# A change to a kernel

A Trainium2 kernel in raw Bass. Each change is traced through the code before it is run; then its result is given, and at the end why.

## The inputs

From the reference program:

~~~python
kernel_name = 'mk_macaron_d1_jaxref_r8_8325b7'
~~~

The reference program's inputs, by name, type and shape:

~~~text
L0_attn_x: float32 [32, 256, 128]
L0_attn_A_log: float32 [128, 16]
L0_attn_B_param: float32 [128, 16]
L0_attn_C_param: float32 [128, 16]
L0_attn_log_dt: float32 [128]
L0_attn_in_w: float32 [256, 128]
L0_attn_in_b: float32 [256]
L0_attn_out_w: float32 [128, 128]
L0_attn_out_b: float32 [128]
L0_attn_ln_g: float32 [128]
L0_attn_ln_b: float32 [128]
L0_ffn_gamma_x: float32 [128]
L0_ffn_gamma_slot: float32 [128]
L0_ffn_slot_embeds: float32 [8, 64, 128]
L0_ffn_w1: float32 [128, 512]
L0_ffn_w2: float32 [512, 128]
~~~

## The kernel

This version passes the check below. Parts that the changes do not touch are left out, as marked.

~~~python
import math
from contextlib import ExitStack
import concourse.bass as bass
from concourse import mybir
F32 = mybir.dt.float32
F32R = mybir.dt.float32r
F16 = mybir.dt.float16
BF16 = mybir.dt.bfloat16
ALU = mybir.AluOpType
ACT = mybir.ActivationFunctionType
AX = mybir.AxisListType.X
P = 128
LN_EPS = 1e-5
RMS_EPS = 1e-12
LOG_A_MIN = math.log(1e-8)
DT_MIN, DT_MAX = 1e-4, 1.0
CLIP = 10.0
HALF = 4096.0
WIDE = 32768.0
def macaron_kernel(nc, x_in, A_log, B_param, C_param, log_dt, in_w, in_b, out_w, out_b,
                   ln_g, ln_b, gamma_x, gamma_slot, slot_embeds, w1, w2, out):
    NB, SEQ, D = x_in.shape
    TT = SEQ // P
    NT = NB * TT
    NS = A_log.shape[1]
    SLOTS = slot_embeds.shape[0] * slot_embeds.shape[1]
    ST = SLOTS // P
    HID = w1.shape[1]
    HT = HID // P
    assert D == P and TT == 2 and ST == 4 and HT == 4 and NB % 2 == 0
    CH = 8
    NCH = D // CH
    RING = 6
    LAG0 = SEQ // 2 - 1
    KP = 384
    XCH = 8
    XB = NB // XCH
    x_dram = x_in.rearrange("b (h p) d -> p (b h) d", p=P)
    out_dram = out.rearrange("b (h p) d -> p (b h) d", p=P)
    resp_dram = nc.dram_tensor("resp_dram", [D, 2, KP], F16, kind="Internal")
    ctx = ExitStack()
    with ctx:
        def sb(name, shape, dt=F32, where=ctx):
            return where.enter_context(nc.sbuf_tensor(name, shape, dt))
        def psum(name, shape):
            return ctx.enter_context(nc.psum_tensor(name, shape, F32))
        def sem(name):
            return ctx.enter_context(nc.semaphore(name))
        x = sb("x", [P, NT, D])
        ident = sb("ident", [P, P])
# ... lines 51 to 80 left out
        upd = sb("upd", [P, TT, D])
        sig = sb("sig", [P, TT, D])
        rsig = sb("rsig", [P, TT, D])
        xn = sb("xn", [P, 2, TT, D + 1], F32)
        xTh = sb("xTh", [P, 2, SEQ], F32R)
        xTl = sb("xTl", [P, 2, SEQ], F32R)
        E_c = sb("E_c", [P, TT, SLOTS], F32)
        E_d = sb("E_d", [P, TT, SLOTS], F32)
        E_cTh = sb("E_cTh", [P, 2, ST, SEQ], F16)
        E_cTl = sb("E_cTl", [P, 2, ST, SEQ], F16)
        slots_n = sb("slots_n", [P, ST, D], F32)
        sTh = sb("sTh", [P, SLOTS], F32R)
        sTl = sb("sTl", [P, SLOTS], F32R)
        hT = sb("hT", [P, HT, SLOTS], F32)
        proch = sb("proch", [P, ST, D], F16)
        procl = sb("procl", [P, ST, D], F16)
        cscale = sb("cscale", [P, 1])
        colmax = sb("colmax", [P, ST], F32)
        ncolmax = sb("ncolmax", [P, ST], BF16)
        rowmax = sb("rowmax", [P, TT], F32)
        nrowmax = sb("nrowmax", [P, TT], F32)
        rowsum = sb("rowsum", [P, 2, TT], F32)
        rrow = sb("rrow", [P, TT], F32)
        hrrow = sb("hrrow", [P, 2, TT], F32)
        rslot = sb("rslot", [P, 2, 2], F32)
        setup = ExitStack()
        raw_w1 = sb("raw_w1", [P, HID], F32, setup)
        raw_se = sb("raw_se", [P, ST, D], F32, setup)
        raw_in = sb("raw_in", [P, 2, D], F32, setup)
# ... lines 110 to 156 left out
        oscale = sb("oscale", [P, 1], F32, setup)
        brep = sb("brep", [P, 2 * D], F32, setup)
        setup.close()
        toep = sb("toep", [P, RING, CH, 2, SEQ], F16)
        res, resb, yg, updc = xc, xm, mT[:, SEQ:].rearrange("p (h d) -> p h d", h=TT), sig
        bankL = psum("bankL", [P, TT, SLOTS])
        bankT = psum("bankT", [P, 2, 512])
        bankH = psum("bankH", [P, 2, 512])
        bankM = psum("bankM", [P, 2, 512])
        LT = bankT[:, :, :].rearrange("p a (s t) -> p (a s) t", t=SEQ)
        SC = 130
        slot_ps = bankH[:, :, 0:2 * SC].rearrange("p a (s c) -> p a s c", c=SC)
        w_se, w_g, w_w1, w_w2, w_ssm, w_io = (sem(n) for n in ("w_se", "w_g", "w_w1", "w_w2", "w_ssm", "w_io"))
        x_in_s = [sem(f"x_in{c}") for c in range(XCH)]
        consts = sem("consts")
        dve_seq = sem("dve_seq")
        pool_seq = sem("pool_seq")
        se_sum, se_floor, se_scale, se_row = (sem(n) for n in ("se_sum", "se_floor", "se_scale", "se_row"))
        seT_ps, se_s, w1h_s, w1_s = (sem(n) for n in ("seT_ps", "se_s", "w1h_s", "w1_s"))
        wsum_s, bound_ps, b2_s, rb_s, w2_s = (sem(n) for n in ("wsum_s", "bound_ps", "b2_s", "rb_s", "w2_s"))
        bias_s, ones_s, rstd_s, EcTh_s, proch_s = (sem(n) for n in ("bias_s", "ones_s", "rstd_s", "EcTh_s", "proch_s"))
        n2_s, nrm_s, in_row, inT_ps, mix_set = (sem(n) for n in ("n2_s", "nrm_s", "in_row", "inT_ps", "mix_set"))
        ssm_exp, logA_s, powers_s, cbs_s = (sem(n) for n in ("ssm_exp", "logA_s", "powers_s", "cbs_s"))
        resp_s = sem("resp_s")
        resp_out = sem("resp_out")
        toep_s = [sem(f"toep{c}") for c in range(RING)]
        bn_s, mv_s, var_s, scale_s = (sem(n) for n in ("bn_s", "mv_s", "var_s", "scale_s"))
        mbn_s, mag_s, mvar_s = (sem(n) for n in ("mbn_s", "mag_s", "mvar_s"))
        xn_s, xT_ps, xTh_s, xT_s = (sem(n) for n in ("xn_s", "xT_ps", "xTh_s", "xT_s"))
        LT_ps, L_ps, Ld_ps = (sem(n) for n in ("LT_ps", "L_ps", "Ld_ps"))
        cmax_s, ncmax_s, rmax_s, nrmax_s = (sem(n) for n in ("cmax_s", "ncmax_s", "rmax_s", "nrmax_s"))
        Ec_s, Ed_s, EcT_ps, EcT_s = (sem(n) for n in ("Ec_s", "Ed_s", "EcT_ps", "EcT_s"))
        rrow_s, hrrow_s = sem("rrow_s"), sem("hrrow_s")
        slots_ps, rslot_s, slots_s = (sem(n) for n in ("slots_ps", "rslot_s", "slots_s"))
        sT_ps, sTh_s, sT_s = (sem(n) for n in ("sT_ps", "sTh_s", "sT_s"))
        h_ps, gelu_s, proc_ps, proc_s = (sem(n) for n in ("h_ps", "gelu_s", "proc_ps", "proc_s"))
        out_ps, x_s = sem("out_ps"), sem("x_s")
        mscale_s, xc_s, xm_s, mT_ps, mT_s = (sem(n) for n in ("mscale_s", "xc_s", "xm_s", "mT_ps", "mT_s"))
        uz_ps, e_s, zc_s, uh_s, u_s = (sem(n) for n in ("uz_ps", "e_s", "zc_s", "uh_s", "u_s"))
# ... lines 196 to 201 left out
        def steps(eng, body, first, loop_from, loop_to, last):
            for i in range(first, loop_from):
                body(i, i % 2, lambda k, i=i: 0 <= i + k < NB)
            with eng.Fori(0, (loop_to - loop_from) // 2, 1) as j:
                for p in range(2):
                    body(j * 2 + (loop_from + p), (loop_from + p) % 2, lambda k: True)
            for i in range(loop_to, last + 1):
                body(i, i % 2, lambda k, i=i: 0 <= i + k < NB)
        def h_bank(k):
            return (bankH[:, 0, :], bankH[:, 1, :], bankM[:, 0, :], bankH[:, 0, :])[k]
        def i_is(i, n):
            return type(i) is int and i == n
        def tile(t, n=1):
            return x[:, bass.ds(t, n), :]
        FFN1 = dict(first=-3, loop_from=3, loop_to=NB - 3, last=NB + 2)
        FFN2 = dict(first=-4, loop_from=2, loop_to=NB - 4, last=NB - 1)
        CONV_ROUNDS = NCH // RING
        def split3(eng, out_ap, ah, al, bh, bl, stop=True, start=True):
            eng.matmul(out_ap, ah, bh, start=start, stop=False)
            eng.matmul(out_ap, ah, bl, start=False, stop=False)
            return eng.matmul(out_ap, al, bh, start=False, stop=stop)
        def toeplitz(s, c, part, lag):
            return toep[:, s, c, part, lag:lag + P]
        def u_part(part, b):
            v = u[:, :, part, :].rearrange("p c (h b) -> p h c b", h=2)
            return v[:, :, :, bass.ds(b, 1)].rearrange("p h c o -> p h (c o)")
        u32 = u[:, :, :, :].rearrange("p c s n -> p (c s n)").bitcast(F32).rearrange("p (c n) -> p c n", n=2 * NB)
        def y_of(c, n):
            return u32[:, bass.ds(c, n), :]
        def conv_bank(s):
            b = (bankH, bankM, bankL)[s // 2]
            return b[:, s % 2, :].rearrange("p (c n) -> p c n", n=2 * NB)
        def conv_rounds(eng, chunk):
            with eng.Fori(0, CONV_ROUNDS, 1) as j:
                for s in range(RING):
                    chunk(j * RING + s, s, j)
            for s in range(NCH - CONV_ROUNDS * RING):
                chunk(CONV_ROUNDS * RING + s, s, CONV_ROUNDS)
        @block.sync
        def _(sp):
            sp.dma_start(raw_se[:, :, :], slot_embeds.rearrange("e t d -> (e t) d")
                         .rearrange("(s p) d -> p s d", p=P)).then_inc(w_se, 16)
            for c in range(XCH):
# ... lines 245 to 252 left out
                if c == 1:
                    sp.dma_start(raw_in[:, :, :], in_w.rearrange("(r p) d -> p r d", p=P)).then_inc(w_io, 16)
                    for r in range(2):
                        sp.dma_start(inb[:, r:r + 1], in_b[r * P:(r + 1) * P].rearrange("(p o) -> p o", o=1))\
                          .then_inc(w_io, 16)
                    sp.dma_start(grow[:, :], ln_g.partition_broadcast(P)).then_inc(w_io, 16)
                    sp.dma_start(brow[:, :], ln_b.partition_broadcast(P)).then_inc(w_io, 16)
                    sp.dma_start(raw_out[:, :], out_w).then_inc(w_io, 16)
                    sp.dma_start(obias[:, :], out_b.partition_broadcast(P)).then_inc(w_io, 16)
            sp.wait_ge(resp_s, 4)
            sp.dma_start(resp_dram[:, :, :], respp[:, :, :]).then_inc(resp_out, 16)
            sp.wait_ge(resp_out, 16)
            sp.wait_ge(mix_set, 1)
            for c in range(NCH):
                s = c % RING
                if c >= RING:
                    sp.wait_ge(conv_ps, c - RING + 1)
                for part in range(2):
                    src = bass.AP(resp_dram, c * CH * 2 * KP + part * KP,
                                  [[1, P], [2 * KP, CH], [1, SEQ]])
                    sp.dma_start(toep[:, s, :, part, :], src).then_inc(toep_s[s], 16)
            with sp.Fori(0, NB // 2, 1) as j:
                sp.wait_ge(x_s, j * 2 + (NB + 2))
                sp.dma_start(out_dram[:, bass.ds(j * 4, 4), :], x[:, bass.ds(j * 4, 4), :]).then_inc(stored, 16)
            sp.wait_ge(stored, 16 * (NB // 2))
        @block.gpsimd
        def _(pool):
            pool.memset(ident[:, :], 0.0).then_inc(consts, 1)
            pool.memset(identb[:, :], 0.0).then_inc(consts, 1)
            pool.memset(flip[:, :], 0.0).then_inc(consts, 1)
            pool.wait_ge(consts, 3)
            for m in (ident, identb):
                pool.affine_select(out=m[:, :], in_=m[:, :], compare_op=ALU.not_equal, fill=1.0, base=0,
                                   pattern=[[-1, P]], channel_multiplier=1).then_inc(consts, 1)
            pool.affine_select(out=flip[:, :], in_=flip[:, :], compare_op=ALU.not_equal, fill=1.0, base=1 - P,
                               pattern=[[1, P]], channel_multiplier=1).then_inc(consts, 1)
            pool.iota(lags[:, :], pattern=[[1, SEQ]], base=0, channel_multiplier=0,
                      allow_small_or_imprecise_dtypes=True).then_inc(consts, 1)
            pool.memset(mhalf[:, :], -0.5).then_inc(consts, 1)
            pool.memset(half[:, :], 0.5).then_inc(consts, 1)
            pool.memset(mone[:, :], -1.0).then_inc(consts, 1)
            pool.wait_ge(consts, 10)
            count = [0]
            def link(ins):
                count[0] += 1
                ins.then_inc(pool_seq, 1)
                pool.wait_ge(pool_seq, count[0])
# ... lines 300 to 303 left out
            link(pool.tensor_scalar(logA[:, :], expA[:, :], dt[:, 0:1], -1.0, ALU.mult, ALU.mult))
            pool.tensor_scalar(logA[:, :], logA[:, :], LOG_A_MIN, 0.0, ALU.max, ALU.min).then_inc(logA_s, 1)
            def gains():
                link(pool.tensor_tensor(cb[:, :], Bp[:, :], Cp[:, :], ALU.mult))
# ... lines 308 to 318 left out
            def response(q):
                n = NS // 2
                pool.wait_ge(powers_s, (q + 1) * n)
                mine = powers[:, q * n:(q + 1) * n, :]
                link(pool.tensor_tensor(mine, mine, cb[:, q * n:(q + 1) * n].unsqueeze(2).to_broadcast([P, n, SEQ]),
                                        ALU.mult))
                while n > 1:
                    n //= 2
                    link(pool.tensor_tensor(mine[:, 0:n, :], mine[:, 0:n, :], mine[:, n:2 * n, :], ALU.add))
                if q == 1:
                    link(pool.tensor_tensor(resp[:, :], powers[:, 0, :], powers[:, NS // 2, :], ALU.add))
            def response_parts():
                pool.memset(respp[:, :, 0:LAG0], 0.0).then_inc(resp_s, 1)
                pool.memset(respp[:, :, LAG0 + SEQ:KP], 0.0).then_inc(resp_s, 1)
                pool.tensor_copy(respp[:, 0, LAG0:LAG0 + SEQ], resp[:, :]).then_inc(resp_s, 1)
                pool.wait_ge(resp_s, 3)
                pool.tensor_tensor(respp[:, 1, LAG0:LAG0 + SEQ], resp[:, :], respp[:, 0, LAG0:LAG0 + SEQ],
                                   ALU.subtract).then_inc(resp_s, 1)
            def centred(dst, b, done, value):
                t = b * TT
                pool.tensor_tensor(dst, tile(t, TT), nmean[:, bass.ds(t, TT)].unsqueeze(2).to_broadcast([P, TT, D]),
                                   ALU.add).then_inc(done, 1)
                pool.wait_ge(done, value)
            def ffn_scale(base, i, par, has):
                if has(3):
                    pool.wait_ge(var_s, i + (base + 4))
                    pool.tensor_tensor(scale_x[:, 1 - par, :], floor_var[:, 1 - par, :], mhalf[:, 0:TT], ALU.pow)\
                        .then_inc(scale_s, 1)
            def body1(i, par, has):
                if has(-2):
                    pool.wait_ge(mscale_s, i - 1)
                    if has(-3):
                        pool.wait_ge(mT_ps, i - 2)
                    centred(xc[:, :, :], i - 2, xc_s, i - 1)
                    pool.tensor_tensor(xm[:, :, :], xc[:, :, :], mix_scale[:, par, :].unsqueeze(2).to_broadcast([P, TT, D]),
                                       ALU.mult).then_inc(xm_s, 1)
                ffn_scale(0, i, par, has)
                if has(-1):
                    pool.wait_ge(mvar_s, 2 * i)
                    pool.tensor_tensor(mix_scale[:, 1 - par, :], mix_var[:, 0, 1 - par, :], mhalf[:, 0:TT],
                                       ALU.pow).then_inc(mscale_s, 1)
                    pool.tensor_tensor(rstd[:, bass.ds((i - 1) * TT, TT)], mix_var[:, 1, 1 - par, :], mhalf[:, 0:TT],
                                       ALU.pow).then_inc(rstd_s, 1)
                if i_is(i, -2):
                    gains()
                if i_is(i, -1):
                    pool.wait_ge(b2_s, 1)
                    pool.tensor_tensor(rb[:, :], b2[:, :], mhalf[:, 0:1], ALU.pow).then_inc(rb_s, 1)
                if i_is(i, 0):
                    pool.wait_ge(n2_s, 1)
                    pool.tensor_tensor(nrm[:, :], n2[:, :], mhalf[:, 0:1], ALU.pow).then_inc(nrm_s, 1)
                for q in range(2):
                    if i_is(i, q):
                        response(q)
                if i_is(i, 2):
                    response_parts()
            def residual(i, has):
                c = i + 4
                if has(3):
                    pool.wait_ge(upd_s, c)
                centred(res[:, :, :], c, rc_s, i + 5)
                pool.tensor_tensor(res2[:, :, :], res[:, :, :],
                                   rstd[:, bass.ds(c * TT, TT)].unsqueeze(2).to_broadcast([P, TT, D]),
                                   ALU.mult).then_inc(res_s, 1)
                pool.wait_ge(res_s, i + 5)
                pool.tensor_tensor(resb[:, :, :], res2[:, :, :], obias[:, :].unsqueeze(1).to_broadcast([P, TT, D]),
                                   ALU.add).then_inc(resb_s, 1)
            def body2(i, par, has):
                if i_is(i, -4):
# ... lines 388 to 397 left out
                    if not i_is(i, -4):
                        residual(i, has)
                ffn_scale(NB, i, par, has)
            steps(pool, body1, **FFN1)
            pool.wait_ge(mT_ps, NB)
            pool.wait_ge(rstd_s, NB)
            steps(pool, body2, **FFN2)
        @block.scalar
        def _(act):
# ... lines 407 to 426 left out
            def second_half(base, i):
                act.wait_ge(sT_ps, i + (base + 1))
                act.activation(sTh[:, :], bankM[:, 0, :], ACT.Copy).then_inc(sTh_s, 1)
                for k in range(HT):
                    act.wait_ge(h_ps, i * HT + (base * HT + k + 1))
                    act.activation(hT[:, k, :], h_bank(k), ACT.Gelu).then_inc(gelu_s, 1)
            def combine_weights(base, i, nxt):
                act.wait_ge(nrmax_s, i + (base + 2))
                for t in range(TT):
                    act.activation(E_c[:, t, :], bankL[:, t, :], ACT.Exp, bias=nrowmax[:, t:t + 1],
                                   accum_out=rowsum[:, nxt, t:t + 1]).then_inc(Ec_s, 1)
            def parts(base, i, nxt, has):
                if has(0):
                    act.wait_ge(proc_ps, i + (base + 1))
                    act.activation(proch[:, :, :].rearrange("p s d -> p (s d)"), bankH[:, 1, :], ACT.Copy)\
                       .then_inc(proch_s, 1)
                if has(1):
                    act.wait_ge(Ld_ps, i + (base + 2))
                    act.activation(E_d[:, :, :], bankL[:, :, :], ACT.Exp).then_inc(Ed_s, 1)
                    act.wait_ge(EcT_ps, i + (base + 2))
                    act.activation(E_cTh[:, nxt, :, :], LT, ACT.Copy, scale=HALF).then_inc(EcTh_s, 1)
            def body1(i, par, has):
                if has(0):
                    second_half(0, i)
                if has(1):
                    combine_weights(0, i, 1 - par)
                if has(-2):
                    act.wait_ge(mT_ps, i - 1)
                    act.activation(mT[:, :], bankH[:, 0, :], ACT.Copy).then_inc(mT_s, 1)
                parts(0, i, 1 - par, has)
                if has(-2):
                    uz = bankM[:, 0, :].rearrange("p (h r c) -> p h r c", h=2, r=2)
                    act.wait_ge(uz_ps, i - 1)
                    act.activation(u_part(0, i - 2), uz[:, :, 0, :], ACT.Copy).then_inc(uh_s, 1)
                    if has(-3):
                        act.wait_ge(e1_s, i - 2)
                    act.activation(sig[:, :, :], uz[:, :, 1, :], ACT.Exp, scale=-1.0).then_inc(e_s, 1)
                    act.activation(z[:, :, bass.ds(i - 2, 1), :].rearrange("p h o c -> p h (o c)"), uz[:, :, 1, :],
                                   ACT.Copy).then_inc(zc_s, 1)
            def body2(i, par, has):
                if has(0):
                    second_half(NB, i)
                if has(1):
                    combine_weights(NB, i, 1 - par)
                if has(4):
                    act.wait_ge(ygT_ps, i + 5)
                    act.activation(mT[:, 0:SEQ], bankH[:, 0, 0:SEQ], ACT.Copy).then_inc(ygT_s, 1)
                parts(NB, i, 1 - par, has)
            steps(act, body1, **FFN1)
            act.sem_inc(y_s, RING)
            def take_y(c, s, j):
                act.wait_ge(conv_ps, c + 1)
                act.activation(y_of(c * CH, CH), conv_bank(s), ACT.Copy).then_inc(y_s, 1)
# ... lines 480 to 482 left out
        def _(dve):
            count = [0]
            def link(ins):
                count[0] += 1
                ins.then_inc(dve_seq, 1)
                dve.wait_ge(dve_seq, count[0])
            for h in range(2):
                e = dve.memset(xn[:, h, :, D:D + 1], 1.0)
            dve.memset(ones[:, :], 1.0).then_inc(ones_s, 1)
            link(dve.memset(brep[:, 0:P], 0.0))
            link(dve.memset(brep[0:1, 0:P], 1.0))
# ... lines 494 to 498 left out
            dve.tensor_tensor(se_n[:, :, :], raw_se[:, :, :],
                              gslot[:, :].unsqueeze(1).to_broadcast([P, ST, D]), ALU.mult).then_inc(se_row, 1)
            dve.wait_ge(se_sum, 1)
            dve.tensor_scalar(ms[:, :], ss[:, :], 1.0 / D, RMS_EPS * RMS_EPS / D, ALU.mult, ALU.max).then_inc(se_floor, 1)
            def slots_scale():
                dve.wait_ge(se_row, 1)
                dve.wait_ge(se_scale, 1)
                for s in range(ST):
                    e = dve.tensor_scalar(se_n[:, s, :], se_n[:, s, :], sef[:, s:s + 1], None, ALU.mult)
                e.then_inc(se_row, 1)
            def slots_parts():
                dve.wait_ge(seT_ps, 1)
                link(dve.tensor_copy(seh[:, :], bankH[:, 0, :]))
                dve.tensor_tensor(sel[:, :], bankH[:, 0, :], seh[:, :].bitcast(F32), ALU.subtract).then_inc(se_s, 1)
            def w1_parts():
                dve.wait_ge(w_w1, 32)
                dve.wait_ge(w1h_s, 1)
                link(dve.tensor_scalar(w1g[:, :], raw_w1[:, :], gxcol[:, 0:1], None, ALU.mult))
                dve.tensor_tensor(w1l[:, :], w1g[:, :], w1h[:, :].bitcast(F32), ALU.subtract).then_inc(w1_s, 1)
            def in_rows():
                dve.wait_ge(w_io, 112)
                link(dve.tensor_tensor(inw[:, :, :], raw_in[:, :, :],
                                       brow[:, :].unsqueeze(1).to_broadcast([P, 2, D]), ALU.mult))
                link(dve.reduce_sum(bias[:, :], inw[:, :, :], AX))
                link(dve.tensor_tensor(bias[:, :], bias[:, :], inb[:, :], ALU.add))
                link(dve.tensor_tensor(inw[:, :, :], raw_in[:, :, :],
                                       grow[:, :].unsqueeze(1).to_broadcast([P, 2, D]), ALU.mult))
                link(dve.tensor_tensor(insq[:, 0, :], inw[:, 0, :], inw[:, 0, :], ALU.mult))
                link(dve.reduce_sum(n2[:, :], insq[:, 0, :], AX))
                dve.tensor_scalar(n2[:, :], n2[:, :], float(D) * 1.01, 1e-30, ALU.mult, ALU.max).then_inc(n2_s, 1)
# ... lines 529 to 541 left out
            def in_parts():
                dve.wait_ge(inT_ps, 1)
                link(dve.tensor_copy(brep[:, :], bankH[:, 0, 0:2 * D]))
                dve.tensor_copy(inT[:, :], bankM[:, 0, 0:2 * D])
                dve.tensor_scalar(outT[:, :], bankM[:, 0, 2 * D:3 * D], oscale[:, 0:1], None, ALU.mult)\
                   .then_inc(bias_s, 1)
            def bias_parts():
                link(dve.tensor_copy(binh[:, :], brep[:, :]))
                link(dve.tensor_tensor(brep[:, :], brep[:, :], binh[:, :].bitcast(F32), ALU.subtract))
                dve.tensor_copy(binh[64:P, :], brep[64:P, :]).then_inc(mix_set, 1)
            def proc_bound():
                dve.wait_ge(bound_ps, 1)
                link(dve.reduce_max(w2max[:, :], bankH[:, 1, 0:D], AX))
                link(dve.tensor_tensor(b2[:, :], w2max[:, :], bankH[:, 1, D:D + 1], ALU.mult))
                dve.tensor_scalar(b2[:, :], b2[:, :], D * 1.01 / (WIDE * WIDE), 1e-30, ALU.mult, ALU.max)\
                   .then_inc(b2_s, 1)
            def w2_scale():
                dve.wait_ge(rb_s, 1)
                dve.wait_ge(w_w2, 16)
                dve.tensor_scalar(w2s[:, :, :], raw_w2[:, :, :], rb[:, 0:1], None, ALU.mult).then_inc(w2_s, 1)
                link(dve.reciprocal(bscale[:, :], rb[:, :]))
                link(dve.tensor_scalar(cscale[:, :], bscale[:, :], 0.5 / HALF, None, ALU.mult))
            def silu_z(i):
                z_b = z[:, :, bass.ds(i - 3, 1), :].rearrange("p h o c -> p h (o c)")
                dve.wait_ge(e1_s, i - 2)
                dve.reciprocal(rsig[:, :, :], upd[:, :, :]).then_inc(sig_s, 1)
                dve.wait_ge(sig_s, i - 2)
                dve.wait_ge(zc_s, i - 2)
                dve.tensor_tensor(z_b, z_b, rsig[:, :, :], ALU.mult).then_inc(z_s, 1)
            def ffn_body(base, i, par, has):
                first = base == 0
                nxt = 1 - par
                if has(1):
# ... lines 575 to 578 left out
                    dve.wait_ge(L_ps, i + (base + 2))
                    dve.reduce_max(rowmax[:, :], bankL[:, :, :], AX).then_inc(rmax_s, 1)
                    dve.wait_ge(LT_ps, i + (base + 2))
                    dve.reduce_max(colmax[:, :], LT, AX).then_inc(cmax_s, 1)
                    dve.wait_ge(rmax_s, i + (base + 2))
                    dve.tensor_scalar(nrowmax[:, :], rowmax[:, :], -1.0, None, ALU.mult).then_inc(nrmax_s, 1)
                    dve.wait_ge(cmax_s, i + (base + 2))
                    dve.tensor_scalar(ncolmax[:, :], colmax[:, :], -1.0, None, ALU.mult).then_inc(ncmax_s, 1)
                elif first and has(-1):
                    dve.wait_ge(x_s, i)
                elif not first and has(3):
# ... lines 590 to 592 left out
                if has(2):
                    dve.wait_ge(xT_ps, i + (base + 3))
                    dve.tensor_copy(xTh[:, par, :], bankM[:, 1, 0:SEQ]).then_inc(xTh_s, 1)
                    dve.wait_ge(xTh_s, i + (base + 3))
                    dve.tensor_tensor(xTl[:, par, :], bankM[:, 1, 0:SEQ], xTh[:, par, :].bitcast(F32),
# ... lines 598 to 645 left out
                if has(3):
                    dve.wait_ge(mv_s, i + (base + 4))
                    dve.tensor_scalar(floor_var[:, nxt, :], mean_var[:, nxt, :, 1],
                                      LN_EPS * RMS_EPS * RMS_EPS / D, None, ALU.max).then_inc(var_s, 1)
                if again:
                    dve.wait_ge(mag_s, i)
                    dve.tensor_scalar(mix_var[:, 0, nxt, :], new_mv[:, :, 1], 1.0 + LN_EPS, LN_EPS * LN_EPS,
                                      ALU.mult, ALU.add)
                    dve.tensor_scalar(mix_var[:, 1, nxt, :], new_mv[:, :, 1], LN_EPS, None, ALU.add).then_inc(mvar_s, 1)
                    dve.tensor_scalar(nmean[:, bass.ds((i - 1) * TT, TT)], new_mv[:, :, 0], -1.0, None, ALU.mult)\
                       .then_inc(mvar_s, 1)
                if first and i_is(i, 1):
                    in_parts()
                if first and has(-2):
                    uz = bankM[:, 0, :].rearrange("p (h r c) -> p h r c", h=2, r=2)
                    dve.wait_ge(uh_s, i - 1)
                    dve.wait_ge(zc_s, i - 1)
                    dve.tensor_tensor(u_part(1, i - 2), uz[:, :, 0, :], u_part(0, i - 2), ALU.subtract).then_inc(u_s, 1)
                side = not first and has(4)
                if side:
                    dve.wait_ge(resb_s, i + 5)
                    dve.wait_ge(o_ps, i + 5)
                    dve.tensor_tensor(upd[:, :, :], bankM[:, 0, 0:SEQ].rearrange("p (h d) -> p h d", h=2),
                                      resb[:, :, :], ALU.add).then_inc(upd_s, 1)
                if first and i_is(i, -1):
                    w2_scale()
                if has(1):
                    dve.wait_ge(Ec_s, i * TT + (base + 2) * TT)
                    dve.reciprocal(rrow[:, :], rowsum[:, nxt, :]).then_inc(rrow_s, 1)
                if side:
                    dve.wait_ge(upd_s, i + 5)
                    dve.tensor_scalar(updc[:, :, :], upd[:, :, :], CLIP, -CLIP, ALU.min, ALU.max).then_inc(updc_s, 1)
                if has(1):
                    dve.wait_ge(rrow_s, i + (base + 2))
                    dve.tensor_scalar(hrrow[:, nxt, :], rrow[:, :], cscale[:, 0:1], None, ALU.mult).then_inc(hrrow_s, 1)
                    dve.wait_ge(slots_ps, i + (base + 2))
                    dve.reciprocal(rslot[:, :, :], slot_ps[:, :, :, D]).then_inc(rslot_s, 1)
                if side:
                    dve.wait_ge(updc_s, i + 5)
                    dve.tensor_tensor(tile((i + 4) * TT, TT), tile((i + 4) * TT, TT), updc[:, :, :], ALU.add)\
                       .then_inc(mixed, 1)
                if has(1):
                    dve.wait_ge(rslot_s, i + (base + 2))
                    dve.tensor_tensor(slots_n[:, :, :].rearrange("p (a s) d -> p a s d", a=2), slot_ps[:, :, :, 0:D],
                                      rslot[:, :, :].unsqueeze(3).to_broadcast([P, 2, 2, D]), ALU.mult)\
                       .then_inc(slots_s, 1)
                if has(1):
                    dve.wait_ge(EcTh_s, i + (base + 2))
                    dve.scalar_tensor_tensor(out=E_cTl[:, nxt, :, :], in0=LT, scalar=HALF, in1=E_cTh[:, nxt, :, :],
                                             op0=ALU.mult, op1=ALU.subtract).then_inc(EcT_s, 1)
                if has(1):
                    dve.wait_ge(sTh_s, i + (base + 2))
                    dve.tensor_tensor(sTl[:, :], bankM[:, 0, :], sTh[:, :].bitcast(F32), ALU.subtract).then_inc(sT_s, 1)
                if has(3):
                    dve.wait_ge(scale_s, i + (base + 4))
# ... lines 701 to 719 left out
        def _(pe):
            def combine(par, t):
                dst = bankM[:, 1, t * D:(t + 1) * D]
                for s in range(ST):
                    eh, el = (m[:, par, s, t * P:(t + 1) * P] for m in (E_cTh, E_cTl))
                    pe.matmul(dst, eh, proch[:, s, :], start=(s == 0), stop=False)
                    pe.matmul(dst, eh, procl[:, s, :], start=False, stop=False)
                    e = pe.matmul(dst, el, proch[:, s, :], start=False, stop=(s == ST - 1))
                return e
            def set_up_slots():
                pe.wait_ge(se_row, 2)
                for s in range(ST):
                    e = pe.transpose(bankH[:, 0, s * P:(s + 1) * P], se_n[:, s, :], ident[:, :])
                e.then_inc(seT_ps, 1)
                pe.wait_ge(ones_s, 1)
                pe.wait_ge(wsum_s, 2)
                for k in range(HT):
                    pe.matmul(bankH[:, 1, 0:D], ones[:, :], w2sq[:, k, :], start=(k == 0), stop=(k == HT - 1))
                pe.matmul(bankH[:, 1, D:D + 1], ones[:, :], w1sum[:, :], start=True, stop=True).then_inc(bound_ps, 1)
            def set_up_mixer():
                pe.wait_ge(in_row, 1)
                pe.wait_ge(w_io, 112)
                for r in range(2):
                    pe.transpose(bankM[:, 0, r * D:(r + 1) * D], inw[:, r, :], ident[:, :])
                    pe.matmul(bankH[:, 0, r * D:(r + 1) * D], bias[:, r:r + 1].to_broadcast([P, P]), ident[:, :],
                              start=True, stop=True)
                pe.transpose(bankM[:, 0, 2 * D:3 * D], raw_out[:, :], ident[:, :]).then_inc(inT_ps, 1)
            def ffn_body(base, i, par, has):
                first = base == 0
                nxt = 1 - par
                side = has(-2) if first else has(4)
                n_side = i - 1 if first else i + 5
                if has(0):
                    pe.wait_ge(slots_s, i + (base + 1))
                    if first and has(-3):
                        pe.wait_ge(u_s, i - 2)
                    if not first:
                        pe.wait_ge(upd_s, min(i + 4, NB) if type(i) is int else i + 4)
                    for s in range(ST):
                        e = pe.transpose(bankM[:, 0, s * P:(s + 1) * P], slots_n[:, s, :], ident[:, :])
                    e.then_inc(sT_ps, 1)
                if has(1):
                    pe.wait_ge(xT_s, i + (base + 2))
# ... lines 763 to 774 left out
                if has(0):
# ... lines 776 to 779 left out
                    for k in range(HT):
                        if k == 3:
                            pe.wait_ge(gelu_s, i * HT + (base * HT + 1))
                        split3(pe, h_bank(k), w1h[:, k * P:(k + 1) * P], w1l[:, k * P:(k + 1) * P],
                               sTh[:, :], sTl[:, :]).then_inc(h_ps, 1)
                if has(2):
                    pe.wait_ge(xn_s, i + (base + 3))
                    if has(-1):
                        pe.wait_ge(x_s, i + base)
                    if has(1):
                        pe.wait_ge(xT_s, i + (base + 2))
                    for t in range(TT):
                        e = pe.transpose(bankM[:, 1, t * P:(t + 1) * P], xn[:, par, t, 0:D], ident[:, :])
                    e.then_inc(xT_ps, 1)
                if first and i_is(i, -2):
                    set_up_slots()
                if has(0):
                    for k in range(2):
                        pe.wait_ge(gelu_s, i * HT + (base * HT + 2 + k))
                        project(k)
                if side:
                    if has(0):
                        pe.wait_ge(gelu_s, i * HT + (base * HT + HT))
                    if first:
                        pe.wait_ge(xm_s, n_side)
# ... lines 805 to 851 left out
                        e = pe.matmul(bankM[:, 0, t * D:(t + 1) * D], mT[:, t * P:(t + 1) * P], outT[:, :],
                                      start=True, stop=True)
                    e.then_inc(o_ps, 1)
                if has(1):
                    pe.wait_ge(Ed_s, i + (base + 2))
                    if has(0):
                        pe.wait_ge(proc_s, i + (base + 1))
                    if first and i_is(i, -1):
                        pe.wait_ge(b2_s, 1)
                    if first and i_is(i, 1):
                        pe.wait_ge(bias_s, 1)
                    if side:
                        pe.wait_ge(mT_s if first else ygT_s, n_side)
                    for s in range(ST):
                        for t in range(TT):
                            e = pe.matmul(slot_ps[:, s // 2, s % 2, 0:D + 1], E_d[:, t, s * P:(s + 1) * P],
                                          xn[:, nxt, t, :], start=(t == 0), stop=(t == TT - 1))
                    e.then_inc(slots_ps, 1)
                if has(0):
                    pe.wait_ge(proc_s, i + (base + 1))
                    if has(2):
                        pe.wait_ge(xT_s, i + (base + 3))
                    combine(par, 0)
                    combine(par, 1).then_inc(out_ps, 1)
            def project(k):
                for s in range(ST):
                    e = pe.matmul(bankH[:, 1, s * D:(s + 1) * D], hT[:, k, s * P:(s + 1) * P], w2s[:, k, :],
                                  start=(k == 0 and s == 0), stop=(k == HT - 1), skip_group_check=True)
                return e
            pe.wait_ge(consts, 10)
            steps(pe, lambda i, par, has: ffn_body(0, i, par, has), **FFN1)
            pe.wait_ge(u_s, NB)
            pe.wait_ge(x_s, NB)
            def convolve(g, s, j):
# ... lines 886 to 903 left out
_INS = ['L0_attn_x', 'L0_attn_A_log', 'L0_attn_B_param', 'L0_attn_C_param', 'L0_attn_log_dt', 'L0_attn_in_w',
        'L0_attn_in_b', 'L0_attn_out_w', 'L0_attn_out_b', 'L0_attn_ln_g', 'L0_attn_ln_b', 'L0_ffn_gamma_x',
        'L0_ffn_gamma_slot', 'L0_ffn_slot_embeds', 'L0_ffn_w1', 'L0_ffn_w2']
def kernel(**inputs):
# ... lines 908 to 913 left out
    for name in _INS:
        a = _np.ascontiguousarray(inputs[name])
        arrays[f"in_{name}"] = a
        args.append(nc.dram_tensor(f"in_{name}", a.shape, _mybir.dt.from_np(a.dtype), kind="ExternalInput").ap())
    args.append(nc.dram_tensor("out_x", inputs['L0_attn_x'].shape, _mybir.dt.from_np(_np.dtype("float32")),
# ... lines 919 to 922 left out
~~~

## The check

Each version is built for the chip and then run in the instruction-level simulator with its race detector on. The run must end, and the outputs must be finite and agree with the reference within bounds. A version can fail by a data race, a semaphore race, a deadlock, NaN or inf, wrong values, a read of memory that it has not written, or a refusal by the build. The simulator fills memory that was never written with NaN and refuses most reads of bytes that still belong to an earlier tile.

## Change 1, to the kernel above

~~~diff
--- before.py
+++ after.py
@@ -17,6 +17,8 @@
 CLIP = 10.0
 HALF = 4096.0
 WIDE = 32768.0
+SHIFT = math.log(HALF)
+ROUND = 2.0 ** -8
 def macaron_kernel(nc, x_in, A_log, B_param, C_param, log_dt, in_w, in_b, out_w, out_b,
                    ln_g, ln_b, gamma_x, gamma_slot, slot_embeds, w1, w2, out):
     NB, SEQ, D = x_in.shape
@@ -30,7 +32,8 @@
     assert D == P and TT == 2 and ST == 4 and HT == 4 and NB % 2 == 0
     CH = 8
     NCH = D // CH
-    RING = 6
+    RING = 8
+    EARLY = 5
     LAG0 = SEQ // 2 - 1
     KP = 384
     XCH = 8
@@ -81,28 +84,37 @@
         upd = sb("upd", [P, TT, D])
         sig = sb("sig", [P, TT, D])
         rsig = sb("rsig", [P, TT, D])
-        xn = sb("xn", [P, 2, TT, D + 1], F32)
+        xn = sb("xn", [P, 2, TT, D], F32)
+        xnh = sb("xnh", [P, 2, TT, D + 1], F16)
+        xnl = sb("xnl", [P, 2, TT, D], F16)
         xTh = sb("xTh", [P, 2, SEQ], F32R)
         xTl = sb("xTl", [P, 2, SEQ], F32R)
         E_c = sb("E_c", [P, TT, SLOTS], F32)
-        E_d = sb("E_d", [P, TT, SLOTS], F32)
-        E_cTh = sb("E_cTh", [P, 2, ST, SEQ], F16)
-        E_cTl = sb("E_cTl", [P, 2, ST, SEQ], F16)
         slots_n = sb("slots_n", [P, ST, D], F32)
         sTh = sb("sTh", [P, SLOTS], F32R)
         sTl = sb("sTl", [P, SLOTS], F32R)
-        hT = sb("hT", [P, HT, SLOTS], F32)
         proch = sb("proch", [P, ST, D], F16)
         procl = sb("procl", [P, ST, D], F16)
+        zero = sb("zero", [P, TT])
         cscale = sb("cscale", [P, 1])
         colmax = sb("colmax", [P, ST], F32)
         ncolmax = sb("ncolmax", [P, ST], BF16)
+        ncm = sb("ncm", [P, 2, ST], F32)
         rowmax = sb("rowmax", [P, TT], F32)
         nrowmax = sb("nrowmax", [P, TT], F32)
         rowsum = sb("rowsum", [P, 2, TT], F32)
         rrow = sb("rrow", [P, TT], F32)
         hrrow = sb("hrrow", [P, 2, TT], F32)
         rslot = sb("rslot", [P, 2, 2], F32)
+        ffn = ExitStack()
+        E_d = sb("E_d", [P, TT, SLOTS], F32, ffn)
+        E_dh = sb("E_dh", [P, TT, SLOTS], F16, ffn)
+        E_dl = sb("E_dl", [P, TT, SLOTS], F16, ffn)
+        E_cTh = sb("E_cTh", [P, 2, ST, SEQ], F16, ffn)
+        E_cTl = sb("E_cTl", [P, 2, ST, SEQ], F16, ffn)
+        hT = sb("hT", [P, HT, SLOTS], F32, ffn)
+        ffn.close()
+        toep_late = sb("toep_late", [P, RING - EARLY, CH, 2, SEQ], F16)
         setup = ExitStack()
         raw_w1 = sb("raw_w1", [P, HID], F32, setup)
         raw_se = sb("raw_se", [P, ST, D], F32, setup)
@@ -157,7 +169,7 @@
         oscale = sb("oscale", [P, 1], F32, setup)
         brep = sb("brep", [P, 2 * D], F32, setup)
         setup.close()
-        toep = sb("toep", [P, RING, CH, 2, SEQ], F16)
+        toep_early = sb("toep_early", [P, EARLY, CH, 2, SEQ], F16)
         res, resb, yg, updc = xc, xm, mT[:, SEQ:].rearrange("p (h d) -> p h d", h=TT), sig
         bankL = psum("bankL", [P, TT, SLOTS])
         bankT = psum("bankT", [P, 2, 512])
@@ -174,6 +186,8 @@
         se_sum, se_floor, se_scale, se_row = (sem(n) for n in ("se_sum", "se_floor", "se_scale", "se_row"))
         seT_ps, se_s, w1h_s, w1_s = (sem(n) for n in ("seT_ps", "se_s", "w1h_s", "w1_s"))
         wsum_s, bound_ps, b2_s, rb_s, w2_s = (sem(n) for n in ("wsum_s", "bound_ps", "b2_s", "rb_s", "w2_s"))
+        Edh_s, Edl_s, xnp_s, ncm_s = (sem(n) for n in ("Edh_s", "Edl_s", "xnp_s", "ncm_s"))
+        xnh_s = sem("xnh_s")
         bias_s, ones_s, rstd_s, EcTh_s, proch_s = (sem(n) for n in ("bias_s", "ones_s", "rstd_s", "EcTh_s", "proch_s"))
         n2_s, nrm_s, in_row, inT_ps, mix_set = (sem(n) for n in ("n2_s", "nrm_s", "in_row", "inT_ps", "mix_set"))
         ssm_exp, logA_s, powers_s, cbs_s = (sem(n) for n in ("ssm_exp", "logA_s", "powers_s", "cbs_s"))
@@ -220,8 +234,10 @@
             eng.matmul(out_ap, ah, bh, start=start, stop=False)
             eng.matmul(out_ap, ah, bl, start=False, stop=False)
             return eng.matmul(out_ap, al, bh, start=False, stop=stop)
+        def toep_slot(s):
+            return toep_early[:, s, :, :, :] if s < EARLY else toep_late[:, s - EARLY, :, :, :]
         def toeplitz(s, c, part, lag):
-            return toep[:, s, c, part, lag:lag + P]
+            return toep_slot(s)[:, c, part, lag:lag + P]
         def u_part(part, b):
             v = u[:, :, part, :].rearrange("p c (h b) -> p h c b", h=2)
             return v[:, :, :, bass.ds(b, 1)].rearrange("p h c o -> p h (c o)")
@@ -229,7 +245,7 @@
         def y_of(c, n):
             return u32[:, bass.ds(c, n), :]
         def conv_bank(s):
-            b = (bankH, bankM, bankL)[s // 2]
+            b = (bankH, bankM, bankL, bankT)[s // 2]
             return b[:, s % 2, :].rearrange("p (c n) -> p c n", n=2 * NB)
         def conv_rounds(eng, chunk):
             with eng.Fori(0, CONV_ROUNDS, 1) as j:
@@ -265,12 +281,14 @@
             sp.wait_ge(mix_set, 1)
             for c in range(NCH):
                 s = c % RING
+                if c == EARLY:
+                    sp.wait_ge(out_ps, NB)
                 if c >= RING:
                     sp.wait_ge(conv_ps, c - RING + 1)
                 for part in range(2):
                     src = bass.AP(resp_dram, c * CH * 2 * KP + part * KP,
                                   [[1, P], [2 * KP, CH], [1, SEQ]])
-                    sp.dma_start(toep[:, s, :, part, :], src).then_inc(toep_s[s], 16)
+                    sp.dma_start(toep_slot(s)[:, :, part, :], src).then_inc(toep_s[s], 16)
             with sp.Fori(0, NB // 2, 1) as j:
                 sp.wait_ge(x_s, j * 2 + (NB + 2))
                 sp.dma_start(out_dram[:, bass.ds(j * 4, 4), :], x[:, bass.ds(j * 4, 4), :]).then_inc(stored, 16)
@@ -291,7 +309,8 @@
             pool.memset(mhalf[:, :], -0.5).then_inc(consts, 1)
             pool.memset(half[:, :], 0.5).then_inc(consts, 1)
             pool.memset(mone[:, :], -1.0).then_inc(consts, 1)
-            pool.wait_ge(consts, 10)
+            pool.memset(zero[:, :], 0.0).then_inc(consts, 1)
+            pool.wait_ge(consts, 11)
             count = [0]
             def link(ins):
                 count[0] += 1
@@ -344,6 +363,17 @@
                     pool.wait_ge(var_s, i + (base + 4))
                     pool.tensor_tensor(scale_x[:, 1 - par, :], floor_var[:, 1 - par, :], mhalf[:, 0:TT], ALU.pow)\
                         .then_inc(scale_s, 1)
+            def xn_parts(base, i, par, has):
+                if has(3):
+                    nxt = 1 - par
+                    pool.wait_ge(xn_s, i + (base + 4))
+                    if has(1):
+                        pool.wait_ge(slots_ps, i + (base + 2))
+                    pool.tensor_tensor(xnh[:, nxt, :, 0:D], xn[:, nxt, :, :],
+                                       zero[:, :].unsqueeze(2).to_broadcast([P, TT, D]), ALU.add).then_inc(xnh_s, 1)
+                    pool.wait_ge(xnh_s, i + (base + 4))
+                    pool.tensor_tensor(xnl[:, nxt, :, :], xn[:, nxt, :, :], xnh[:, nxt, :, 0:D], ALU.subtract)\
+                        .then_inc(xnp_s, 1)
             def body1(i, par, has):
                 if has(-2):
                     pool.wait_ge(mscale_s, i - 1)
@@ -372,6 +402,7 @@
                         response(q)
                 if i_is(i, 2):
                     response_parts()
+                xn_parts(0, i, par, has)
             def residual(i, has):
                 c = i + 4
                 if has(3):
@@ -398,6 +429,7 @@
                     if not i_is(i, -4):
                         residual(i, has)
                 ffn_scale(NB, i, par, has)
+                xn_parts(NB, i, par, has)
             steps(pool, body1, **FFN1)
             pool.wait_ge(mT_ps, NB)
             pool.wait_ge(rstd_s, NB)
@@ -442,7 +474,9 @@
                        .then_inc(proch_s, 1)
                 if has(1):
                     act.wait_ge(Ld_ps, i + (base + 2))
-                    act.activation(E_d[:, :, :], bankL[:, :, :], ACT.Exp).then_inc(Ed_s, 1)
+                    act.activation(E_dh[:, :, :], bankL[:, :, :], ACT.Exp).then_inc(Edh_s, 1)
+                    for t in range(TT):
+                        act.activation(E_d[:, t, :], bankL[:, t, :], ACT.Exp).then_inc(Ed_s, 1)
                     act.wait_ge(EcT_ps, i + (base + 2))
                     act.activation(E_cTh[:, nxt, :, :], LT, ACT.Copy, scale=HALF).then_inc(EcTh_s, 1)
             def body1(i, par, has):
@@ -487,7 +521,7 @@
                 ins.then_inc(dve_seq, 1)
                 dve.wait_ge(dve_seq, count[0])
             for h in range(2):
-                e = dve.memset(xn[:, h, :, D:D + 1], 1.0)
+                e = dve.memset(xnh[:, h, :, D:D + 1], 1.0)
             dve.memset(ones[:, :], 1.0).then_inc(ones_s, 1)
             link(dve.memset(brep[:, 0:P], 0.0))
             link(dve.memset(brep[0:1, 0:P], 1.0))
@@ -583,7 +617,11 @@
                     dve.wait_ge(rmax_s, i + (base + 2))
                     dve.tensor_scalar(nrowmax[:, :], rowmax[:, :], -1.0, None, ALU.mult).then_inc(nrmax_s, 1)
                     dve.wait_ge(cmax_s, i + (base + 2))
-                    dve.tensor_scalar(ncolmax[:, :], colmax[:, :], -1.0, None, ALU.mult).then_inc(ncmax_s, 1)
+                    for k, slack in enumerate((ROUND, -ROUND)):
+                        e = dve.tensor_scalar(ncm[:, k, :], colmax[:, :], -1.0 - slack, SHIFT, ALU.mult, ALU.add)
+                    e.then_inc(ncm_s, 1)
+                    dve.wait_ge(ncm_s, i + (base + 2))
+                    dve.tensor_tensor(ncolmax[:, :], ncm[:, 0, :], ncm[:, 1, :], ALU.min).then_inc(ncmax_s, 1)
                 elif first and has(-1):
                     dve.wait_ge(x_s, i)
                 elif not first and has(3):
@@ -656,17 +694,21 @@
                        .then_inc(mvar_s, 1)
                 if first and i_is(i, 1):
                     in_parts()
-                if first and has(-2):
-                    uz = bankM[:, 0, :].rearrange("p (h r c) -> p h r c", h=2, r=2)
-                    dve.wait_ge(uh_s, i - 1)
-                    dve.wait_ge(zc_s, i - 1)
-                    dve.tensor_tensor(u_part(1, i - 2), uz[:, :, 0, :], u_part(0, i - 2), ALU.subtract).then_inc(u_s, 1)
                 side = not first and has(4)
                 if side:
                     dve.wait_ge(resb_s, i + 5)
                     dve.wait_ge(o_ps, i + 5)
                     dve.tensor_tensor(upd[:, :, :], bankM[:, 0, 0:SEQ].rearrange("p (h d) -> p h d", h=2),
                                       resb[:, :, :], ALU.add).then_inc(upd_s, 1)
+                if has(1):
+                    for t in range(TT):
+                        dve.wait_ge(Ed_s, i * TT + ((base + 1) * TT + 1 + t))
+                        dve.tensor_tensor(E_dl[:, t, :], E_d[:, t, :], E_dh[:, t, :], ALU.subtract).then_inc(Edl_s, 1)
+                if first and has(-2):
+                    uz = bankM[:, 0, :].rearrange("p (h r c) -> p h r c", h=2, r=2)
+                    dve.wait_ge(uh_s, i - 1)
+                    dve.wait_ge(zc_s, i - 1)
+                    dve.tensor_tensor(u_part(1, i - 2), uz[:, :, 0, :], u_part(0, i - 2), ALU.subtract).then_inc(u_s, 1)
                 if first and i_is(i, -1):
                     w2_scale()
                 if has(1):
@@ -686,9 +728,10 @@
                        .then_inc(mixed, 1)
                 if has(1):
                     dve.wait_ge(rslot_s, i + (base + 2))
-                    dve.tensor_tensor(slots_n[:, :, :].rearrange("p (a s) d -> p a s d", a=2), slot_ps[:, :, :, 0:D],
-                                      rslot[:, :, :].unsqueeze(3).to_broadcast([P, 2, 2, D]), ALU.mult)\
-                       .then_inc(slots_s, 1)
+                    for a in range(2):
+                        dve.tensor_tensor(slots_n[:, 2 * a:2 * a + 2, :], slot_ps[:, a, :, 0:D],
+                                          rslot[:, a, :].unsqueeze(2).to_broadcast([P, 2, D]), ALU.mult)\
+                           .then_inc(slots_s, 1)
                 if has(1):
                     dve.wait_ge(EcTh_s, i + (base + 2))
                     dve.scalar_tensor_tensor(out=E_cTl[:, nxt, :, :], in0=LT, scalar=HALF, in1=E_cTh[:, nxt, :, :],
@@ -750,12 +793,13 @@
                 side = has(-2) if first else has(4)
                 n_side = i - 1 if first else i + 5
                 if has(0):
-                    pe.wait_ge(slots_s, i + (base + 1))
                     if first and has(-3):
                         pe.wait_ge(u_s, i - 2)
                     if not first:
                         pe.wait_ge(upd_s, min(i + 4, NB) if type(i) is int else i + 4)
                     for s in range(ST):
+                        if s % 2 == 0:
+                            pe.wait_ge(slots_s, i * 2 + (base * 2 + 1 + s // 2))
                         e = pe.transpose(bankM[:, 0, s * P:(s + 1) * P], slots_n[:, s, :], ident[:, :])
                     e.then_inc(sT_ps, 1)
                 if has(1):
@@ -789,7 +833,7 @@
                     if has(1):
                         pe.wait_ge(xT_s, i + (base + 2))
                     for t in range(TT):
-                        e = pe.transpose(bankM[:, 1, t * P:(t + 1) * P], xn[:, par, t, 0:D], ident[:, :])
+                        e = pe.transpose(bankM[:, 1, t * P:(t + 1) * P], xn[:, par, t, :], ident[:, :])
                     e.then_inc(xT_ps, 1)
                 if first and i_is(i, -2):
                     set_up_slots()
@@ -852,8 +896,18 @@
                         e = pe.matmul(bankM[:, 0, t * D:(t + 1) * D], mT[:, t * P:(t + 1) * P], outT[:, :],
                                       start=True, stop=True)
                     e.then_inc(o_ps, 1)
-                if has(1):
-                    pe.wait_ge(Ed_s, i + (base + 2))
+                def slots_passes(parts, first_pass, last_pass):
+                    for s in range(ST):
+                        dst = slot_ps[:, s // 2, s % 2, :]
+                        for n, (ed, xp, cols) in enumerate(parts):
+                            for t in range(TT):
+                                e = pe.matmul(dst[:, 0:cols], ed[:, t, s * P:(s + 1) * P], xp[:, nxt, t, :],
+                                              start=(first_pass and n == 0 and t == 0),
+                                              stop=(last_pass and t == TT - 1), skip_group_check=True)
+                    return e
+                if has(1):
+                    pe.wait_ge(Edh_s, i + (base + 2))
+                    pe.wait_ge(xnp_s, i + (base + 2))
                     if has(0):
                         pe.wait_ge(proc_s, i + (base + 1))
                     if first and i_is(i, -1):
@@ -862,16 +916,16 @@
                         pe.wait_ge(bias_s, 1)
                     if side:
                         pe.wait_ge(mT_s if first else ygT_s, n_side)
-                    for s in range(ST):
-                        for t in range(TT):
-                            e = pe.matmul(slot_ps[:, s // 2, s % 2, 0:D + 1], E_d[:, t, s * P:(s + 1) * P],
-                                          xn[:, nxt, t, :], start=(t == 0), stop=(t == TT - 1))
-                    e.then_inc(slots_ps, 1)
+                    slots_passes(((E_dh, xnh, D + 1), (E_dh, xnl, D)), True, False)
                 if has(0):
                     pe.wait_ge(proc_s, i + (base + 1))
                     if has(2):
                         pe.wait_ge(xT_s, i + (base + 3))
                     combine(par, 0)
+                if has(1):
+                    pe.wait_ge(Edl_s, i * TT + ((base + 2) * TT))
+                    slots_passes(((E_dl, xnh, D + 1),), False, True).then_inc(slots_ps, 1)
+                if has(0):
                     combine(par, 1).then_inc(out_ps, 1)
             def project(k):
                 for s in range(ST):
~~~

### Trace

1. The diff in order:
   - Constants `SHIFT`, `ROUND` and `EARLY = 5`; `RING` goes 6 to 8.
   - `xn` loses its ones column; `xnh` (F16, D+1) and `xnl` are new.
   - `zero` and `ncm` are new. The FFN tiles move into a stack that closes before `toep_late`; `toep_early` overlays the setup tiles.
   - Semaphores `Edh_s`, `Edl_s`, `xnp_s`, `ncm_s`, `xnh_s` are new.
   - `toep_slot` is added, and `conv_bank` gains bankT.
   - SP waits `out_ps >= NB` before chunk 5. Pool gets an eleventh `consts` increment and `xn_parts`.
   - ScalarE writes `E_dh`, then `E_d` per t (`Ed_s` twice per trip).
   - VectorE: shifted `ncolmax`, `E_dl`, a later `u_part(1)`, and `slots_n` in two instructions (`slots_s` twice).
   - TensorE: the `slots_s` wait per pair, then three slot passes, with the third between `combine(par, 0)` and `combine(par, 1)`.

2. Does `toep_late` fit over the FFN tiles? `toep_late` takes 3·8·2·256·2 = 24576 bytes per partition. The FFN tiles take 4096 + 2048 + 2048 + 4096 + 4096 + 8192 = 24576 bytes. The ranges coincide exactly, so the FFN tiles do not extend into the setup tiles by that arithmetic. The rest of the space total cannot be formed because declarations are left out; the net growth is small, since `toep_early` is 40960 bytes against 49152 before.

3. Can the DMA of chunk 5 overwrite FFN1 data still in use? `out_ps` rises once per item, so NB means `combine(par, 1)` of item NB-1. That matmul follows every FFN1 read of `hT`, `E_cTh`, `E_cTl`, `E_dh` and `E_dl` on TensorE, and the Trainium skill's TensorE page says matmuls complete in program order. `E_d` is read by VectorE for `E_dl`, and TensorE awaited `Edl_s` before that. This closes.

4. RING = 8 with NCH = 16 gives two rounds, no tail. Slots 6 and 7 use bankT. Before convolving, TensorE has `pe.wait_ge(x_s, NB)`; VectorE's last `LT` read precedes the last x update in its order. The body of `convolve` is left out, so its own waits are not judged.

5. Counts of `consts`: 3 memsets, 3 selects, iota, then 4 memsets make 11. `pool.wait_ge(consts, 11)` matches. TensorE still waits 10, and the eleventh increment belongs to `zero`, the last on that queue, which TensorE does not read. The GPSIMD queue is FIFO per core, and an instruction's increment needs all eight cores, so the tenth follows the ten needed writes. Closed.

6. `xn_parts`, trip i: waits `xn_s >= i+base+4` (item i+3), and with `has(1)` `slots_ps >= i+base+2` (item i+1). Both items share the buffer `nxt`, so the old `xnh`/`xnl` have been consumed. `xnl` waits for `xnh_s`, and TensorE waits `xnp_s >= i+base+2` for item i+1, posted two trips earlier. At i = -3 the pool writes item 0 without a slots wait, as nothing older exists in FFN1; in FFN2 `pool.wait_ge(mT_ps, NB)` comes first. The ones column is written at VectorE's start, long before; VectorE's `xn` rewrite follows its `slots_ps` wait, which itself stands behind `xnp_s`. Closed.

7. `E_dl` waits `Ed_s >= i*2 + (base+1)*2 + 1 + t`. For base 0, i = -1 that is 1, then 2; for i = 0 it is 3, then 4. TensorE's `Edl_s >= i*2 + (base+2)*2` gives 2, then 4. `slots_s` for item 0 is awaited at 1 and 2, item 1 at 3 and 4, matching two increments per trip. Counts agree.

8. Does the wait before `combine(par, 1)` make a cycle? `E_dl` needs ScalarE's `E_d`, which needs `Ld_ps` and the current `proc_ps`; TensorE's projection precedes the slot passes. The moved `u_part` waits on `uh_s`, which ScalarE posts after `EcTh_s`, without needing `slots_ps`. The FFN2 `upd` before `E_dl` needs `o_ps`, issued before the slot passes. No cycle appears in printed lines; the left-out part of `ffn_body` is not judged.

9. The accumulation itself. `slot_ps[:, s // 2, s % 2, :]` places s = 0 and 1 in bankH bank 0 (columns 0–129 and 130–259), and s = 2 and 3 in bank 1. Before the change each s ran `start=(t == 0)` through `stop` before the next s began. Now the first call runs s = 0 with four matmuls and no end, then s = 1 starts with `start=(first_pass and n == 0 and t == 0)`, true again. What does that start do to s = 0? The Trainium skill's PSUM page states that a first matmul clears the written bits, not the data, of the whole 2 KiB bank in the quadrants written. All 128 partitions are written, so the bits of columns 0–128 are cleared while s = 0's group is open.

10. The second call carries `False, True`, so start is false. For s = 0, t = 0 the bits are clear: `E_dl·xnh` overwrites the partial sum. t = 1 adds. Only the residue sum is left in s = 0. For s = 1 nothing cleared the bits later, so it adds correctly. The same happens to s = 2 against s = 3. Between the calls only `combine(par, 0)` runs, in bankM, so nothing restores the bits. `skip_group_check=True` is set, which takes away a group check. `project` in the same kernel uses `start=(k == 0 and s == 0)` and relies on exactly this bank-wide clear.

11. What follows? `rslot` is the reciprocal of column D, for s = 0 and 2 now the sum of 256 rounding residues of either sign. `slots_n` becomes a ratio of residue sums, unrelated to the softmax average. A sum of exactly zero would give inf, but with weights up to about 4096 the leading residues are not tiny, so an exact zero is unlikely. Half of the slots are wrong for every batch item, in both FFNs.

12. The range of `E_dh`: the exponent is shifted so the column peak is near 4096, and `ROUND` takes the smaller side for either sign, below 65504 for F16. The shift cancels in the normalisation. No overflow arises there.

13. Ranking: no race or deadlock is shown in printed lines, while the lost partial sums of s = 0 and s = 2 are certain on every schedule. The hardware rule raises no error, so the run should end with finite, wrong slots. Inf through a zero residue sum is a lesser possibility. The forecast is wrong values.

Verdict before the run: it gives wrong values (chance of passing: 4 in 100).

### Result

The version produced NaN or inf.

~~~text
NonfiniteError: proch has 94 nonfinite elements, 0.1434326171875%
~~~

## Trying a fix

Steps 9 and 10 found the fault. The 94 nonfinite elements are 0.1434% of the 65536 in `proch`, an F16 tile fed by `slots_n`; residue ratios for s = 0 and 2 likely exceed the F16 range there, which step 11 did not foresee.

~~~diff
--- before.py
+++ after.py
@@ -903,5 +903,5 @@
                             for t in range(TT):
                                 e = pe.matmul(dst[:, 0:cols], ed[:, t, s * P:(s + 1) * P], xp[:, nxt, t, :],
-                                              start=(first_pass and n == 0 and t == 0),
+                                              start=(first_pass and s % 2 == 0 and n == 0 and t == 0),
                                               stop=(last_pass and t == TT - 1), skip_group_check=True)
                     return e
~~~

Only s = 0 and s = 2 now clear their banks, before anything of the new sums is there. The first matmuls of s = 1 and s = 3 find clear bits in disjoint columns and overwrite; the third pass adds to all four. No wait, count or space changes. The left risk is a second fault in precision or in the left-out convolution waits, hidden by the early stop. Chance of passing: 88 in 100.

The patched version passed the check.

The run confirms that one start per bank ends the failure, though not on a chip, where the patched version was not run. It does not show that the nonfinite values came from F16 overflow, which stays likely. The patch cures the fault and gives up nothing: the three passes, and `combine(par, 0)` between them, stay. Clearing per bank with `s % 2 == 0` follows the start that `project` already uses.

## Why change 1 failed

The rule is on the Trainium skill's PSUM page: a `first_mm` matmul clears the written bits, not the data, of the whole 2 KiB bank in the quadrants written. Before the change each block finished both t matmuls before the next block's start, so losing its bits did no harm. By that page a chip would lose the same sums; not run.

The trace in hindsight. Steps 9 and 10 reached the cause. Step 11 stopped at "unrelated to the softmax average" and tested non-finite values only as "A sum of exactly zero would give inf". Step 13 then said "finite, wrong slots". No step carried the oversized ratio to the next narrow store.

The printed path was `slots_n`, then `sTh` and `sTl`, then `hT`, then `project`, then `proch`, declared F16. `D * 1.01 / (WIDE * WIDE)` in `proc_bound` appears to leave only a factor of about two below 65504, so a small denominator is likely enough. Step 12 checked F16 range for `E_dh` alone.

The zero-sum case in step 13 comes from the same lost sums, and the patched version restores those sums.

To carry over. When a change leaves an accumulation group open while another group starts in the same PSUM bank and quadrants, check which start clears its bits. If a normaliser is lost that way, follow the ratio to every F16 store before forecasting finite values.
